# A change to a kernel

A Trainium2 kernel in raw Bass. Each change is traced through the code before it is run; then its result is given, and at the end why.

## The inputs

The reference program's inputs, by name, type and shape:

~~~text
L0_attn_x: float32 [16, 256, 128]
L0_attn_Wq: float32 [128, 128]
L0_attn_Wk: float32 [128, 128]
L0_attn_Wv: float32 [128, 128]
L0_attn_Wbeta: float32 [64, 128]
L0_attn_bbeta: float32 [64]
L0_attn_Wmix: float32 [64, 128]
L0_attn_bmix: float32 [64]
L0_attn_Wout: float32 [128, 128]
L0_attn_bout: float32 [128]
L0_attn_ln_g: float32 [128]
L0_attn_ln_b: float32 [128]
L0_ffn_Wr: float32 [8, 128]
L0_ffn_W1: float32 [8, 128, 512]
L0_ffn_b1: float32 [8, 512]
L0_ffn_W2: float32 [8, 512, 128]
L0_ffn_b2: float32 [8, 128]
L0_ffn_fw1: float32 [128, 512]
L0_ffn_fb1: float32 [512]
L0_ffn_fw2: float32 [512, 128]
L0_ffn_fb2: float32 [128]
L1_attn_decay: float32 [16]
L1_attn_Wq: float32 [128, 128]
L1_attn_Wv: float32 [128, 128]
L1_attn_Wg: float32 [128, 128]
L1_attn_Wo: float32 [128, 128]
L1_attn_ln_gamma: float32 [128]
L1_attn_ln_beta: float32 [128]
L1_ffn_wqkv: float32 [2, 128, 1536]
L1_ffn_q_scale: float32 [2, 64]
L1_ffn_k_scale: float32 [2, 64]
L1_ffn_wo: float32 [2, 512, 128]
L1_ffn_ln_g: float32 [2, 128]
L1_ffn_ln_b: float32 [2, 128]
L1_ffn_w1: float32 [2, 128, 682]
L1_ffn_b1: float32 [2, 682]
L1_ffn_w2: float32 [2, 341, 128]
L1_ffn_b2: float32 [2, 128]
~~~

## The kernel

This version passes the check below. Parts that the changes do not touch are left out, as marked.

~~~python
from collections import namedtuple
from contextlib import ExitStack
import concourse.bass as bass
from concourse import mybir
F32 = mybir.dt.float32
BF16 = mybir.dt.bfloat16
F32R = mybir.dt.float32r
ALU = mybir.AluOpType
ACT = mybir.ActivationFunctionType
AX = mybir.AxisListType
P = 128
NSEQ, SEQ = 16, 256
T = NSEQ * SEQ
CH = 512
NCH = T // CH
SPC = CH // SEQ
# ... lines 17 to 26 left out
DEPTH, HEADS, DH, WIN = 2, 8, 64, 64
INNER = HEADS * DH
NB = INNER // P
# ... lines 30 to 39 left out
def chunk(c):
    return bass.ds(c * CH, CH)
class Kernel:
    def __init__(self, nc, dram, out, ctx):
        self.nc, self.dram, self.out, self.ctx = nc, dram, out, ctx
        self.started, self.turned, self.stored, self.weights_in = (
            ctx.enter_context(nc.semaphore(n)) for n in ("started", "tiles_turned", "tiles_stored", "weights_in"))
# ... lines 47 to 50 left out
        self.ps = [ctx.enter_context(nc.psum_tensor(f"bank{i}", [P, CH], F32)) for i in range(8)]
# ... lines 52 to 67 left out
    k.XT = k.sb("XT", [P, T])
    k.H = k.sb("H", [P, T + CH])
# ... lines 70 to 78 left out
def store(k):
    nc = k.nc
    of = k.out.rearrange("b t d -> (b t) d").rearrange("(n p) d -> p n d", p=P)
    with ExitStack() as ctx:
        tok = k.sb("tok_out", [P, NT, P], ctx=ctx)
        sem = lambda n: ctx.enter_context(nc.semaphore(n))
        total, written = map(sem, ("total", "y_written"))
# ... lines 86 to 88 left out
        def _(dve):
            for q in range(NCH):
                cols = slice(q * CH, (q + 1) * CH)
                nc.vector.tensor_tensor(k.XT[:, cols], k.XT[:, cols], k.H[:, cols], ALU.add).then_inc(total, 1)
        @block.tensor
        def _(pe):
            for n in range(NT):
# ... lines 96 to 98 left out
                t = nc.tensor.transpose(k.ps[(n // 4) % 2][:, (n % 4) * P:(n % 4 + 1) * P],
                                        k.XT[:, n * P:(n + 1) * P], k.const["ident"][:])
# ... lines 101 to 103 left out
        def _(act):
            for q in range(NCH):
                act.wait_ge(turned, q + 1)
                nc.scalar.activation(tok[:, 4 * q:4 * q + 4, :], k.ps[q % 2][:].rearrange("p (a b) -> p a b", a=4),
                                     ACT.Copy).then_inc(copied, 1)
# ... lines 109 to 114 left out
EARLY = 24
ROW = P + 2
Routes = namedtuple("Routes", "lg pr oh1 oh2 oh val eq mx sm rs p1 p2 v over one fb slot elig")
# ... lines 118 to 124 left out
def route_chances(dve, x, n, step):
    step(dve.tensor_reduce(x.sm, x.pr, AX.X, ALU.add))
    step(dve.reciprocal(x.rs, x.sm))
    step(dve.tensor_tensor(x.pr, x.pr, wide_column(x.rs, n), ALU.mult))
def route_top_value(k, dve, x, n, n0, step, top):
    index = k.const["iota8"][:, n0:n0 + n, :]
    step(dve.tensor_reduce(top, x.pr, AX.X, ALU.max))
    step(dve.tensor_tensor(x.eq, x.pr, wide_column(top, n), ALU.is_equal))
    step(dve.tensor_tensor(x.val, x.eq, index, ALU.mult))
# ... lines 134 to 137 left out
def route_top(k, dve, x, n, n0, step, top, hot):
    route_top_value(k, dve, x, n, n0, step, top)
    route_top_place(k, dve, x, n, n0, step, hot)
def eligible(nc, x, e, n, before, elig_r):
    nc.vector.tensor_tensor(x.elig, x.oh[:, :, e], x.fb, ALU.is_gt).then_inc(elig_r, 1)
    nc.vector.wait_ge(elig_r, 2 * e + 1)
    nc.vector.tensor_tensor_scan(before[:, 1:n + 1], x.one, x.elig, 0.0, ALU.mult, ALU.add).then_inc(elig_r, 1)
# ... lines 145 to 148 left out
def share_sum(dve, x, step):
    step(dve.tensor_tensor(x.sm, x.p1, x.p2, ALU.add))
    step(dve.tensor_scalar(x.sm, x.sm, 1e-9, None, ALU.max))
def share_out(k, dve, x, n, n0, step):
    tiles = slice(n0, n0 + n)
    step(dve.reciprocal(x.rs, x.sm))
    dve.tensor_tensor(k.share[:, 0, tiles], x.p1, x.rs, ALU.mult)
    return dve.tensor_tensor(k.share[:, 1, tiles], x.p2, x.rs, ALU.mult)
def late_logits(k, n):
    at = (n - EARLY) * NE
    return k.nc.tensor.matmul(k.ps[7][:, at:at + NE], k.H[:, n * P:(n + 1) * P], k.const["wr"][:], start=True, stop=True)
# ... lines 160 to 163 left out
def route_places(k, dve, x, n, n0, bank, step, placed):
    tiles = slice(n0, n0 + n)
    step(dve.tensor_tensor(x.val, bank[:, 0:NE * n].rearrange("p (e n) -> p n e", n=n), k.const["slotbase"][:, tiles, :], ALU.add))
    for c, hot in enumerate((x.oh1, x.oh2)):
        step(dve.tensor_tensor(x.eq, x.val, hot, ALU.mult))
        step(dve.tensor_reduce(x.slot, x.eq, AX.X, ALU.add))
        dve.scalar_tensor_tensor(k.dst[:, c, tiles], x.fb, float(NE * CAP), x.slot, ALU.mult, ALU.add).then_inc(placed, 1)
        dve.wait_ge(placed, c + 1)
    step(dve.tensor_copy(k.fbb[:, tiles], x.fb))
def linear_attention(k, w):
    nc, ps = k.nc, k.ps
    with ExitStack() as big:
# ... lines 176 to 186 left out
        with ExitStack() as ctx:
# ... lines 188 to 192 left out
            sem = lambda n: ctx.enter_context(nc.semaphore(n))
            const_in = sem("const_in")
            k.first_spent = const_in.num
            ident_in, gate_in = sem("ident_in"), sem("gate_weights_in")
            x_in = [sem(f"x_in{q}") for q in range(NCH)]
            stats_r, mean_r, logged, rstd_r, normed, x_turned, x_kept, h_turned, h_kept = map(sem, (
                "tok_stats_r", "tok_mean_r", "tok_logged", "tok_rstd_r", "tok_normed_r", "x_turned", "x_kept", "h_turned", "h_kept"))
            diff, logits, gates, clipped, emptied, wout_mm = map(sem, (
# ... lines 201 to 225 left out
            def _(pe):
# ... lines 227 to 240 left out
                def gate(c):
# ... lines 242 to 245 left out
                    for m in range(M0):
                        nc.tensor.matmul(ps[bank + m][:], w["wbeta"][:, m, :], k.H[:, chunk(c)], start=True, stop=True)
                    nc.tensor.matmul(ps[bank + 2][:], wmixd[:], k.H[:, chunk(c)], start=True, stop=True).then_inc(logits, 1)
# ... lines 249 to 264 left out
                nc.tensor.matmul(ps[BH][:, 0:1], k.const["centre"][:], w["vec0"][:, 4:5], start=True, stop=True).then_inc(wout_mm, 1)
            @block.scalar
            def _(act):
                nc.scalar.preload_act_table_set(LNEXP)
                act.wait_ge(k.started, 1)
                def keep_input(q):
                    act.wait_ge(x_turned, q + 1)
                    nc.scalar.activation(k.XT[:, chunk(q)], ps[BX][:], ACT.Copy).then_inc(x_kept, 1)
                def root(q):
                    r = rs[:, 4 * q:4 * q + 4]
                    act.wait_ge(mean_r, q + 1)
                    nc.scalar.activation(r, mv[:, 4 * q:4 * q + 4, 1:2].rearrange("p n o -> p (n o)"), ACT.Ln,
                                         bias=k.eps[:, 0:1]).then_inc(logged, 1)
                    act.wait_ge(logged, q + 1)
                    nc.scalar.activation(r, r, ACT.Exp, scale=-0.5).then_inc(rstd_r, 1)
                for q in range(NCH):
                    keep_input(q)
                    root(q)
# ... lines 283 to 285 left out
                for c in range(NCH):
                    bank = gate_bank(c)
                    act.wait_ge(logits, c + 1)
                    for m in range(M0):
                        nc.scalar.activation(beta[m][:, chunk(c)], ps[bank + m][:], ACT.Sigmoid,
                                             bias=w["vec0"][:, m:m + 1]).then_inc(gates, 1)
                    nc.scalar.activation(mix(0, c), ps[bank + 2][:], ACT.Sigmoid, bias=bd[:, 0:1]).then_inc(gates, 1)
                    nc.scalar.activation(mix(1, c), ps[bank + 2][:], ACT.Sigmoid, bias=bd[:, 1:2],
                                         scale=-1.0).then_inc(gates, 1)
                act.wait_ge(k.weights_in, 16 * len(SCAN_WEIGHTS))
            @block.vector
            def _(dve):
                nc.vector.memset(k.H[:, T:T + CH], 0.0)
# ... lines 299 to 309 left out
                def scale(q):
# ... lines 311 to 314 left out
                def keep_normed(q):
                    dve.wait_ge(h_turned, q + 1)
                    nc.vector.tensor_copy(k.H[:, chunk(q)], ps[BH][:]).then_inc(h_kept, 1)
                def clip(c):
                    dve.wait_ge(gates, 4 * c + 2)
                    for m in range(M0):
                        nc.vector.tensor_scalar(beta[m][:, chunk(c)], beta[m][:, chunk(c)], BMIN, BMAX,
# ... lines 322 to 324 left out
                scale(0)
# ... lines 326 to 330 left out
                nc.vector.tensor_tensor(bd[:, 0:1], w["vec0"][:, 2:3], w["vec0"][:, 3:4], ALU.subtract).then_inc(diff, 1)
                nc.vector.tensor_tensor(bd[:, 1:2], w["vec0"][:, 3:4], w["vec0"][:, 2:3], ALU.subtract).then_inc(diff, 1)
                for q in range(1, NCH):
                    scale(q)
# ... lines 335 to 346 left out
        with ExitStack() as ctx:
            buf = lambda n: k.sb(n, [P, CH], ctx=ctx)
            ka, kb, qa, qb, ek, eq, phk, phq = map(buf, ("ka", "kb", "qa", "qb", "ek", "eq", "phk", "phq"))
# ... lines 350 to 354 left out
            spread = rounded("spread_r", [P, D0, P])
            phk_parts = [rounded(f"phk_{part}", [P, CH]) for part in ("hi", "lo")]
            share_parts = [[rounded(f"phq_share_{part}{m}", [P, CH]) for m in range(M0)] for part in ("hi", "lo")]
# ... lines 358 to 363 stand in the diff
            column = lambda i: spent[:, (6 * NE + i) * EARLY:(6 * NE + i + 1) * EARLY]
            late_cols = k.sb("route_cols", [P, 5, EARLY], ctx=ctx)
            oh = k.sb("oh_early", [P, EARLY, NE], ctx=ctx)
# ... lines 367 to 369 left out
            sem = lambda n: ctx.enter_context(nc.semaphore(n))
            (k_mm, q_mm, v_mm, u_mm, den_mm, p_mm, sum_mm, rot, rope_sum, exped, plus1, phi, v_sb, k_scan, u_done, s_scan,
             t_done, kp_done, ln_den, rden, shared, mixed_r, eps_set, spread_r, phk_hi, phk_lo, share_hi, share_lo) = map(sem, (
                 "k_mm", "q_mm", "v_mm", "u_mm", "den_mm", "p_mm", "sum_mm", "rot", "rope_sum", "exped", "plus1", "phi", "v_sb",
                 "k_scan", "u_done", "s_scan", "t_done", "kp_done", "ln_den", "rden", "phq_shared", "phq_mixed", "deps_set",
                 "spread_made", "phk_hi", "phk_lo", "share_hi", "share_lo"))
# ... lines 376 to 381 stand in the diff
            k.scan_spent = counted.num
            BK, BKS, BR, BV, BO = 0, 1, 2, 3, 7
            NS = 2 * D0
# ... lines 385 to 390 left out
                    sp.dma_start(k.ys[q * 8 * P:(q + 1) * 8 * P, :].rearrange("(p t) w -> p t w", p=P),
                                 empty[:, 0:8, 0:P]).then_inc(k.cleared, 16)
                sp.wait_ge(k.cleared, 16 * N_CLEAR)
# ... lines 394 to 405 stand in the diff
                    nc.tensor.matmul(ps[BK][:], w["wq0"][:], k.H[:, chunk(c)], start=True, stop=True)
                    nc.tensor.matmul(ps[BKS][:], w["wq0s"][:], k.H[:, chunk(c)], start=True, stop=True).then_inc(q_mm, 1)
                def values(c):
                    if c > 0:
                        pe.wait_ge(ln_den, 2 * c)
                    nc.tensor.matmul(ps[BR][:], w["wv0"][:], k.H[:, chunk(c)], start=True, stop=True).then_inc(v_mm, 1)
                def keys_spread(c, d):
# ... lines 413 to 415 left out
                    for part in range(2):
                        m = nc.tensor.matmul(ps[BV + d][:], spread[:, d, :], phk_parts[part][:], start=(part == 0), stop=(part == 1))
                    m.then_inc(u_mm, 1)
                def denominator(c, m):
                    if m == 0:
                        if c > 1:
                            pe.wait_ge(logged2, c - 1)
                        else:
                            pe.wait_ge(v_sb, c + 1)
                    else:
                        pe.wait_ge(ln_den, 2 * c + 1)
                    pe.wait_ge(kp_done, 2 * c + m + 1)
                    nc.tensor.matmul(ps[BR][:], w["headsum"][:], K[m][:], start=True, stop=True).then_inc(den_mm, 1)
                def queries_spread(c, i):
# ... lines 430 to 434 left out
                    for part in range(2):
                        m = nc.tensor.matmul(ps[BV + i % 4][:], spread[:, i // 2, :], share_parts[part][i % 2][:],
                                             start=(part == 0), stop=(part == 1))
                    m.then_inc(p_mm, 1)
                def summed(c, i):
                    pe.wait_ge(t_done, NS * c + i + 1)
                    if i == 0 and c > 0:
                        pe.wait_ge(z_done, c)
                    nc.tensor.matmul(ps[BO][:], wout[:], TT[i % 4][:], start=(i == 0), stop=(i == NS - 1)).then_inc(sum_mm, 1)
                def z_variance(c):
                    pe.wait_ge(squared1, c + 1)
# ... lines 446 to 452 stand in the diff
                def x_centre(c):
                    pe.wait_ge(resid, c + 1)
# ... lines 455 to 470 stand in the diff
                                             start=True, stop=True)
                    m.then_inc(lg_mm, 1)
# ... lines 473 to 479 stand in the diff
                                     start=False, stop=True).then_inc(counted, 1)
                def x_variance(c):
                    pe.wait_ge(squared2, c + 1)
                    pe.wait_ge(logged1, c + 1)
                    if c > 0:
                        pe.wait_ge(lg_sb, min(c, EARLY // 4))
                    nc.tensor.matmul(ps[BR][:], k.const["mean"][:], sq2[:], start=True, stop=True).then_inc(var2, 1)
                def turn_rows(q):
                    if q == 0:
                        pe.wait_ge(t_done, NS * NCH)
                        pe.wait_ge(normed2, EARLY // 4)
                    if q >= 4:
                        pe.wait_ge(tok_sb, q - 3)
                    for n in range(4 * q, 4 * q + 4):
                        t = nc.tensor.transpose(ps[BV + q % 4][:, (n % 4) * P:(n % 4 + 1) * P], k.H[:, n * P:(n + 1) * P],
# ... lines 495 to 529 stand in the diff
                        queries_spread(c, 5)
                        queries_spread(c, 6)
# ... lines 532 to 553 stand in the diff
                count_early(0)
                z_variance(c)
# ... lines 556 to 569 left out
                pe.wait_ge(z_done, NCH)
                pe.wait_ge(normed2, NCH - 1)
# ... lines 572 to 574 left out
            def _(act):
                nc.scalar.preload_act_table_set(LNEXP)
                act.wait_ge(eps_set, 1)
                def den_log(c, m):
                    act.wait_ge(den_mm, 2 * c + m + 1)
                    if c > 0:
                        act.wait_ge(shared, 2 * c + m - 1)
                    nc.scalar.activation(lden[m][:], ps[BR][:], ACT.Ln, bias=deps[:, 0:1]).then_inc(ln_den, 1)
                def inverse(c, m):
                    act.wait_ge(ln_den, 2 * c + m + 1)
                    nc.scalar.activation(lden[m][:], lden[m][:], ACT.Exp, scale=-1.0).then_inc(rden, 1)
                def share_high(c, m):
                    act.wait_ge(shared, 2 * c + m + 1)
                    if c > 0:
                        act.wait_ge(p_mm, NS * c + m - 1)
                    nc.scalar.activation(share_parts[0][m][:], mixed[m][:], ACT.Copy).then_inc(share_hi, 1)
                def key_high(c):
                    act.wait_ge(phi, 2 * c + 1)
                    if c > 0:
                        act.wait_ge(u_mm, 4 * c)
                    nc.scalar.activation(phk_parts[0][:], phk[:], ACT.Copy).then_inc(phk_hi, 1)
                def keep_values(c):
# ... lines 597 to 599 left out
                    nc.scalar.activation(vs[c % 2][:], ps[BR][:], ACT.Copy).then_inc(v_sb, 1)
                def exponent(c, which):
                    a, b, e = ((ka, kb, ek), (qa, qb, eq))[which]
                    act.wait_ge(rope_sum, 2 * c + 1 + which)
                    nc.scalar.activation(e[:], a[:], ACT.Exp).then_inc(exped, 1)
                    nc.scalar.activation(b[:], a[:], ACT.Copy, bias=1.0).then_inc(plus1, 1)
                def bias(c):
                    nc.scalar.activation(k.XT[:, chunk(c)], k.XT[:, chunk(c)], ACT.Identity, bias=w["vec0"][:, 6:7]).then_inc(biased, 1)
                def z_square(c):
                    act.wait_ge(z_done, c + 1)
                    nc.scalar.activation(sq1[:], z[:], ACT.Square).then_inc(squared1, 1)
                def keep_logits(c):
                    act.wait_ge(lg_mm, c + 1)
# ... lines 613 to 624 stand in the diff
                    if q == 0:
                        act.wait_ge(mixed_r, 2 * NCH)
                    act.wait_ge(turned, q + 1)
                    nc.scalar.activation(k.tok[:, 4 * q:4 * q + 4, 0:P], ps[BV + q % 4][:].rearrange("p (a b) -> p a b", a=4),
                                         ACT.Copy).then_inc(tok_sb, 1)
# ... lines 630 to 673 stand in the diff
            def _(dve):
                nc.vector.memset(deps[:], DEN_EPS).then_inc(eps_set, 1)
                nc.vector.tensor_copy(spread[:], w["spread"][:]).then_inc(spread_r, 1)
                nc.vector.memset(k.taken[:, :, 0:1], 0.0)
                cos, sin = w["rope0"][:, 0, :], w["rope0"][:, 1, :]
# ... lines 679 to 686 stand in the diff
                    dve.wait_ge(plus1, 2 * c + 1 + which)
                    if c > 0 and which == 0:
                        dve.wait_ge(phk_lo, c)
                    if c > 0 and which == 1:
                        dve.wait_ge(kp_done, 2 * c)
                        dve.wait_ge(mixed_r, 2 * c)
                    nc.vector.scalar_tensor_tensor(out[:], e[:], 1.0, x1[:], ALU.min, ALU.max).then_inc(phi, 1)
                def key_state(c, m):
                    dve.wait_ge(phi, 2 * c + 1)
                    if c > 0:
                        dve.wait_ge(den_mm, 2 * (c - 1) + m + 1)
                    nc.vector.tensor_tensor_scan(K[m][:], beta[m][:, chunk(c)], phk[:], 0.0, ALU.mult, ALU.add).then_inc(k_scan, 1)
                def outer(c, d):
                    dve.wait_ge(u_mm, 4 * c + d + 1)
                    dve.wait_ge(v_sb, c + 1)
                    nc.vector.tensor_tensor(ps[BV + d][:], ps[BV + d][:], vs[c % 2][:], ALU.mult).then_inc(u_done, 1)
                def state(c, i):
                    dve.wait_ge(u_done, 4 * c + i // 2 + 1)
                    nc.vector.tensor_tensor_scan(S[i][:], beta[i % 2][:, chunk(c)], ps[BV + i // 2][:], 0.0,
                                                 ALU.mult, ALU.add).then_inc(s_scan, 1)
                def term(c, i):
                    dve.wait_ge(p_mm, NS * c + i + 1)
                    dve.wait_ge(s_scan, NS * c + i + 1)
                    if NS * c + i >= 4:
                        dve.wait_ge(sum_mm, NS * c + i - 3)
# ... lines 712 to 720 stand in the diff
                    dve.wait_ge(biased, c + 1)
                    nc.vector.tensor_tensor(k.XT[:, chunk(c)], k.XT[:, chunk(c)], zg[:], ALU.add).then_inc(resid, 1)
                steps_done = [0]
                def step(ins):
                    steps_done[0] += 1
                    ins.then_inc(route_step, 1)
# ... lines 727 to 732 stand in the diff
                def expert_end(e):
# ... lines 734 to 795 stand in the diff
                route_top_value(k, nc.vector, x, EARLY, 0, step, x.p2)
                residual(c)
# ... lines 798 to 804 stand in the diff
                expert_end(1)
                expert_start(2)
                z_scale(c)
                x_add(c)
# ... lines 809 to 814 left out
                x_scale(c)
                expert_end(7)
                route_places(k, nc.vector, x, EARLY, 0, ps[BKS], step, placed)
            @block.gpsimd
            def _(pool):
                def key_dot(c, m):
                    pool.wait_ge(k_scan, 2 * c + m + 1)
                    pool.wait_ge(phi, 2 * c + 2)
# ... lines 823 to 832 left out
                    pool.wait_ge(phk_hi, c + 1)
                    nc.gpsimd.tensor_tensor(phk_parts[1][:], phk[:], phk_parts[0][:].bitcast(F32), ALU.subtract).then_inc(phk_lo, 1)
# ... lines 835 to 859 stand in the diff
                                      k.share[:, 0, 0:EARLY]).then_inc(tails, 1)
                nc.gpsimd.tensor_copy(k.tok[:, 0:EARLY, P + 1:P + 2].rearrange("p n o -> p (n o)").bitcast(mybir.dt.uint32),
# ... lines 862 to 882 left out
UNITS = 5
AMONG = (3, 4, 5, 6)
def routing(k, w, wide, slots):
    nc, ps = k.nc, k.ps
    with ExitStack() as ctx:
# ... lines 888 to 895 left out
        before = k.sb("before", [P, LATE + 1], BF16, ctx)
# ... lines 897 to 902 left out
        sem = lambda n: ctx.enter_context(nc.semaphore(n))
        (small_in, logit_mm, shifted, exped, route_step, elig_r, counted, turned, tok_sb, routed, tails, h_hi, h_lo,
         gelu, g_hi, g_lo, unit_mm, mask_mm, z_mm, mask_sb, z_r, added, placed) = map(sem, (
# ... lines 906 to 911 left out
        outer = lambda c: ps[1 + UNITS + c % 2]
        raw_in = [sem(f"raw_in{i}") for i in range(4)]
# ... lines 914 to 937 left out
        def _(pe):
# ... lines 939 to 961 left out
            def sums(c):
# ... lines 963 to 966 left out
                for j in range(NJ):
                    pe.wait_ge(g_lo, NJ * c + j + 1)
                    for a, b in PASSES:
                        o = nc.tensor.matmul(outer(c)[:], wide["w2e"][a][:, NE, j * P:(j + 1) * P],
# ... lines 971 to 976 left out
            for n in range(EARLY, NT):
                q = n // 4
                t = nc.tensor.transpose(row_bank(q)[:, (n % 4) * P:(n % 4 + 1) * P], k.H[:, n * P:(n + 1) * P],
# ... lines 980 to 1025 left out
        def _(act):
            def rounded(i):
                n, e = pieces[i]
                act.wait_ge(raw_in[i % 4], 16 * (i // 4 + 1))
                nc.scalar.activation(wide[n][0][:, e, :], raw[:, i % 4, :], ACT.Copy).then_inc(w_hi, 1)
            def rows(q):
                act.wait_ge(turned, q - EARLY // 4 + 1)
                nc.scalar.activation(tok[:, 4 * q:4 * q + 4, 0:P], row_bank(q)[:].rearrange("p (a b) -> p a b", a=4),
                                     ACT.Copy).then_inc(tok_sb, 1)
            def split_high(c):
                if c > 1:
                    act.wait_ge(unit_mm, NJ * (c - 1))
                nc.scalar.activation(Hp[0][:, c % 2, :], k.H[:, chunk(c)], ACT.Copy).then_inc(h_hi, 1)
# ... lines 1039 to 1050 left out
            for i in range(NCH + 1):
                if i < NCH:
                    for j in range(NJ):
# ... lines 1054 to 1057 left out
                        nc.scalar.activation(G[:, j, :], inner(u)[:], ACT.Gelu, bias=w["b1e"][:, NE, j:j + 1]).then_inc(gelu, 1)
# ... lines 1059 to 1063 left out
                if i > 0:
# ... lines 1065 to 1068 left out
                    nc.scalar.activation(WE, ps[0][:], ACT.Copy).then_inc(mask_sb, 1)
        @block.vector
        def _(dve):
# ... lines 1072 to 1087 left out
            def split_low(c):
                dve.wait_ge(h_hi, c + 1)
                V.tensor_tensor(Hp[1][:, c % 2, :], k.H[:, chunk(c)], Hp[0][:, c % 2, :].bitcast(F32),
# ... lines 1091 to 1100 left out
            route_top(k, V, x, LATE, EARLY, step, x.p1, x.oh1)
            step(V.scalar_tensor_tensor(x.pr, x.oh1, -2.0, x.pr, ALU.mult, ALU.add))
            route_top(k, V, x, LATE, EARLY, step, x.p2, x.oh2)
            step(V.tensor_tensor(x.oh, x.oh1, x.oh2, ALU.add))
# ... lines 1105 to 1113 left out
            for i in range(NCH + 1):
# ... lines 1115 to 1129 left out
                if i > 0:
# ... lines 1131 to 1133 left out
                    V.scalar_tensor_tensor(outer(c)[:], outer(c)[:], w["b2e"][:, NE:NX], WE,
                                           ALU.add, ALU.mult).then_inc(z_r, 1)
                    dve.wait_ge(z_r, c + 1)
                    V.tensor_tensor(k.XT[:, chunk(c)], outer(c)[:], k.XT[:, chunk(c)], ALU.add).then_inc(added, 1)
def expert_layers(k, w, wide, slots, Y, y_in):
    nc, ps = k.nc, k.ps
    with ExitStack() as ctx:
# ... lines 1141 to 1146 left out
        sem = lambda n: ctx.enter_context(nc.semaphore(n))
# ... lines 1148 to 1151 left out
        S = len(STEPS)
# ... lines 1153 to 1216 left out
        def _(act):
# ... lines 1218 to 1223 left out
            def finish(s):
# ... lines 1225 to 1228 left out
                nc.scalar.activation(Yf[:, s % 2, 0:nt * P], ps[4 + s % 2][:, 0:nt * P], ACT.Identity,
                                     bias=w["b2e"][:, e:e + 1]).then_inc(y_sb, 1)
            split_high(0)
            for i in range(S + 1):
                if i + 1 < S:
                    split_high(i + 1)
                if i < S:
                    e, t0, nt = STEPS[i]
                    for j in range(NJ):
# ... lines 1238 to 1240 left out
                        nc.scalar.activation(G[:, j, 0:nt * P], ps[j][:, 0:nt * P], ACT.Gelu,
                                             bias=w["b1e"][:, e, j:j + 1]).then_inc(gelu, 1)
# ... lines 1243 to 1284 left out
def combine(k, Y, y_in):
    nc, ps = k.nc, k.ps
    with ExitStack() as ctx:
        sem = lambda n: ctx.enter_context(nc.semaphore(n))
        summed_pool, summed_dve, turned, resid = map(sem, ("pair_sum_pool", "pair_sum_dve", "pair_turned", "resid_e"))
# ... lines 1290 to 1373 left out
def prepare_split(k, l, raw, pool):
# ... lines 1375 to 1385 left out
    for i in range(2):
        scale = raw["qks"][:, i, :].rearrange("p (o d) -> p o d", o=1).to_broadcast([P, 2 * SPC, DH])
# ... lines 1388 to 1392 left out
def retention(k):
    nc, ps = k.nc, k.ps
    with ExitStack() as ctx:
# ... lines 1396 to 1403 left out
        sem = lambda n: ctx.enter_context(nc.semaphore(n))
        dec_r, v_mm, q_mm, g_mm, h_r, state, y_r, gm_r, gate_act, gate_r, ygm_r, yg_r, o_mm, resid, normed = map(
            sem, ("dec_r", "v1_mm", "q1_mm", "g1_mm", "h1_r", "state1", "y1_r", "gm1_r", "gate_act",
                  "gate1_r", "ygm1_r", "yg1_r", "o1_mm", "resid1", "x1_normed"))
        centred, squared, var = ([sem(f"{n}_r{i}") for i in range(3)] for n in ("centred", "squared", "var"))
        root_r = [sem(f"root_r{i}") for i in range(3)]
        BX, BVAR, BV, BQ, BG, BO = (0, 5, 7), 1, 2, 3, 4, 6
# ... lines 1411 to 1482 left out
        def _(act):
# ... lines 1484 to 1491 left out
            def root(i, c):
                act.wait_ge(root_r[i], 2 * c + 1)
                nc.scalar.activation(rs[i][:], rs[i][:], ACT.Exp, scale=-0.5).then_inc(root_r[i], 1)
# ... lines 1495 to 1536 left out
        def _(dve):
# ... lines 1538 to 1548 left out
            def scale(c):
# ... lines 1550 to 1578 left out
            def residual(c):
                dve.wait_ge(o_mm, c + 1)
                nc.vector.tensor_tensor(k.XT[:, chunk(c)], ps[BO][:], k.XT[:, chunk(c)], ALU.add).then_inc(resid, 1)
            def x_scale(c):
                dve.wait_ge(root_r[2], 2 * c + 2)
                nc.vector.tensor_tensor(k.H[:, chunk(c)], ps[BX[2]][:], rs[2][:], ALU.mult).then_inc(normed, 1)
# ... lines 1585 to 1606 left out
def shift_tokens(k, done, dst, cols):
    first, last = shifted_views(k, cols)
# ... lines 1609 to 1613 left out
RING = 4
# ... lines 1615 to 1617 left out
def local_layer(k, l, shared):
    here = lambda g: chunk(g - l * NCH)
    G0, G1, L = l * NCH, (l + 1) * NCH, l + 1
    nc, ps = k.nc, k.ps
    with ExitStack() as big:
# ... lines 1623 to 1627 left out
        with ExitStack() as ctx:
# ... lines 1629 to 1634 left out
            QK = [k.sb(f"QK{l}_{i}", [P, 2 * NB, CH], ctx=ctx) for i in range(2)]
# ... lines 1636 to 1647 left out
            BX, BS, BT, BO = (0, 1), (2, 3), (4, 5), (6, 7)
# ... lines 1649 to 1670 left out
            def _(pool):
# ... lines 1672 to 1682 left out
                def scale_keys(c, par, t):
# ... lines 1684 to 1687 left out
                    scale = rn[:, par, t, HEADS:2 * HEADS].rearrange("p (h o) -> p h o", o=1)
                    nc.gpsimd.tensor_tensor(x, x, scale.to_broadcast([P, HEADS, DH]), ALU.mult).then_inc(normed, 1)
                def scale_weights(c, p):
                    wait_alone(k, pool, rden_r, NPAIR * c + p + 1)
                    x = W[:, p % RING, :].rearrange("p (a b) -> p a b", a=4)
                    scale = rden[:, p % RING, :].rearrange("p (a o) -> p a o", o=1)
# ... lines 1694 to 1736 left out
            def _(pe):
# ... lines 1738 to 1776 left out
                def scores(c, par, p):
# ... lines 1778 to 1782 left out
                    for blk, tiles in enumerate((slice(0, 2), slice(0, 2), slice(2, 0, -1), slice(2, 4))):
                        for i in range(2):
                            rows = slice(DH * i, DH * (i + 1))
                            o = s * SEQ + blk * WIN
                            keys = QK[par][rows, NB + b, s * SEQ:(s + 1) * SEQ].rearrange("p (a w) -> p a w", w=WIN)[:, tiles, :]
# ... lines 1788 to 1942 left out
            def _(dve):
                nc.vector.memset(sums[:, :, :, 1:2], CLIP2)
                nc.vector.memset(lnb[:], 0.5 * LN_SHIFT * 0.6931471805599453).then_inc(made, 1)
                def rotate(g, t):
                    n, i = NTILE * g + t, t % 2
                    for qk in range(2):
                        dve.wait_ge(squared, 2 * n + qk + 1)
                        need(dve, turned, 2 * n - 2 - qk)
                        x = ps[BX[(t + qk) % 2]][:].rearrange("p (o h d) -> p o h d", o=1, d=DH).to_broadcast([P, 2, HEADS, DH])
                        y = tab[:, qk, 2 * (t % SPC):2 * (t % SPC) + 2, :].rearrange("p c (o d) -> p c o d", o=1)
                        nc.vector.tensor_tensor(R[:, i, qk, :, :].rearrange("p c (h d) -> p c h d", d=DH), x,
                                                y.to_broadcast([P, 2, HEADS, DH]), ALU.mult).then_inc(rotated, 1)
# ... lines 1955 to 2021 left out
        with ExitStack() as ctx:
# ... lines 2023 to 2034 left out
            BX, BV, BO = (0, 1), 2, 3
# ... lines 2036 to 2131 left out
            def _(act):
# ... lines 2133 to 2143 left out
                def gelus(pair, i, j):
# ... lines 2145 to 2149 left out
                    nc.scalar.activation(U[0:rows, i, j, :], g_bank(n)[0:rows, :], ACT.Gelu,
                                         bias=w["vec2"][0:rows, V_B1G + j:V_B1G + j + 1]).then_inc(gelu, 1)
# ... lines 2152 to 2178 left out
            def _(dve):
# ... lines 2180 to 2203 left out
                def residual(pair, i):
                    c = first(pair) + i
                    dve.wait_ge(x_mm, c + 1)
                    nc.vector.scalar_tensor_tensor(k.H[:, here(c)], ps[BO][:], w["vec2"][:, V_B2:V_B2 + 1],
                                                   k.H[:, here(c)], ALU.add, ALU.add).then_inc(resid, 1)
# ... lines 2209 to 2247 left out
def constants():
# ... lines 2249 to 2262 left out
    cos, sin = np.cos(fr).astype(f)[:, d % half].T, np.sin(fr).astype(f)[:, d % half].T
    sin = sin * np.where(d < half, -1, 1).astype(f)[:, None]
    c["rope0"] = np.stack([np.tile(cos, SPC), np.tile(sin, SPC)], 1)
    spread = np.zeros((P, D0, P), f)
# ... lines 2267 to 2281 left out
    scale = np.power(base[None, :], ((t - SEQ // 2) / f(WIN // 2))[:, None])
# ... lines 2283 to 2288 left out
def layouts(a):
# ... lines 2290 to 2305 left out
    add = lambda x, y: np.concatenate([x, y[None]], 0)
# ... lines 2307 to 2336 left out
~~~

## The check

Each version is built for the chip and then run in the instruction-level simulator with its race detector on. The run must end, and the outputs must be finite and agree with the reference within bounds. A version can fail by a data race, a semaphore race, a deadlock, NaN or inf, wrong values, a read of memory that it has not written, or a refusal by the build. The simulator fills memory that was never written with NaN and refuses most reads of bytes that still belong to an earlier tile. The race detector takes semaphore waits and drains, with what follows from them, as order. Queue order serves between TensorE's matmuls and transposes, except in the row-tile case below; on another engine it does not order a compute instruction's write after an earlier compute instruction's read, whatever the distance. It also counts as data races, when nothing orders them, two engines on one PSUM bank and 32-partition quadrant, reads included; two matmuls from different row tiles of one tiling mode into one bank and quadrant; and two Pool instructions in which different Q7 cores both read or both write the same 16 partitions, the cores being counted from each operand's start partition. A wait on an engine's compute instruction covers its earlier compute instructions. Most reads of SBUF or PSUM bytes last written under another tensor's name are refused, padding included.

## Change 1, to the kernel above

~~~diff
--- before.py
+++ after.py
@@ -358,6 +358,7 @@
             lden = [buf(f"lden{m}") for m in range(M0)]
             TT = [buf(f"T{i}") for i in range(4)]
             z, zg, sq1, sq2, rs1, rs2 = map(buf, ("z0", "zg0", "z0_sq", "x0_sq", "z0_rs", "x0_rs"))
+            centred = w["spread"][:].rearrange("p a b -> p (a b)")
             deps = k.sb("deps", [P, 1], ctx=ctx)
             spent = empty[:].rearrange("p a b -> p (a b)")
             wide_view = lambda i: spent[:, i * EARLY * NE:(i + 1) * EARLY * NE].rearrange("p (n e) -> p n e", e=NE)
@@ -376,6 +377,7 @@
             (z_done, squared1, var1, logged1, rstd1, scaled, biased, resid, centred2, squared2, var2, logged2, rstd2,
              normed2) = map(sem, ("z_done", "z_squared", "z_var", "z_logged", "z_rstd", "z_scaled", "x_biased", "resid0",
                                   "x_centred", "x_squared", "x_var", "x_logged", "x_rstd", "x_normed"))
+            z_gained, q_swapped, q_sin, centred_sb = map(sem, ("z_gained", "q_swapped_sb", "q_sin", "x_centred_sb"))
             lg_mm, lg_sb, route_step, shifted, share_set, tails, placed, turned, tok_sb, elig_r, counted = map(sem, (
                 "early_logits", "logits_sb", "early_step", "early_shifted", "early_shares", "early_tails", "early_placed",
                 "early_turned", "early_rows_sb", "early_elig", "early_counted"))
@@ -394,12 +396,14 @@
             @block.tensor
             def _(pe):
                 def keys(c):
-                    if c > 0:
+                    if c > 2:
+                        pe.wait_ge(centred_sb, c - 2)
+                    elif c > 0:
                         pe.wait_ge(rot, 2 * c)
-                    if c > 2:
-                        pe.wait_ge(normed2, c - 2)
                     nc.tensor.matmul(ps[BK][:], w["wk0"][:], k.H[:, chunk(c)], start=True, stop=True)
                 def keys_swapped(c):
+                    if c > 0:
+                        pe.wait_ge(q_swapped, c)
                     nc.tensor.matmul(ps[BKS][:], w["wk0s"][:], k.H[:, chunk(c)], start=True, stop=True).then_inc(k_mm, 1)
                 def queries(c):
                     pe.wait_ge(rot, 2 * c + 1)
@@ -446,7 +450,7 @@
                     if c + 2 < NCH:
                         pe.wait_ge(v_sb, c + 3)
                     elif c + 1 < NCH:
-                        pe.wait_ge(lg_sb, EARLY // 4)
+                        pe.wait_ge(ln_den, 2 * NCH)
                     else:
                         pe.wait_ge(logged2, c)
                     nc.tensor.matmul(ps[BR][:], k.const["mean"][:], sq1[:], start=True, stop=True).then_inc(var1, 1)
@@ -455,16 +459,13 @@
                     if c + 2 < NCH:
                         pe.wait_ge(rot, 2 * (c + 2) + 2)
                     else:
-                        pe.wait_ge(normed2, c)
+                        pe.wait_ge(centred_sb, c)
                     nc.tensor.matmul(ps[BK][:], k.const["centre"][:], k.XT[:, chunk(c)], start=True, stop=True).then_inc(centred2, 1)
                 def router(c):
                     if c == 0:
                         pe.wait_ge(k.late_in, 16 * N_LATE)
                     pe.wait_ge(normed2, c + 1)
-                    if c + 1 < EARLY // 4:
-                        pe.wait_ge(logged1, c + 2)
-                    else:
-                        pe.wait_ge(ln_den, 2 * NCH)
+                    pe.wait_ge(logged1, c + 2)
                     for t in range(4):
                         n = 4 * c + t
                         m = nc.tensor.matmul(ps[BR][:, t * NE:(t + 1) * NE], k.H[:, n * P:(n + 1) * P], k.const["wr"][:],
@@ -473,7 +474,7 @@
                 def count_early(e):
                     cols = slice(e * EARLY, (e + 1) * EARLY)
                     if e == 0:
-                        pe.wait_ge(rot, 2 * NCH)
+                        pe.wait_ge(q_swapped, NCH)
                     pe.wait_ge(elig_r, 2 * e + 2)
                     nc.tensor.matmul(ps[BKS][:, cols], k.const["tri"][:], elig[:], start=True, stop=False)
                     nc.tensor.matmul(ps[BKS][:, cols], k.const["ones"][:], k.taken[:, e, 0:EARLY],
@@ -495,35 +496,29 @@
                                                 k.const["ident"][:])
                     t.then_inc(turned, 1)
                 pe.wait_ge(spread_r, 1)
-                for c in range(-1, NCH):
-                    last, now, more = 0 < c, 0 <= c, c + 1 < NCH
-                    if now:
-                        denominator(c, 1)
-                    if last:
-                        summed(c - 1, 6)
-                    if more:
-                        keys(c + 1)
-                    if last:
-                        summed(c - 1, 7)
+                for c in range(-2, NCH):
+                    last, now, more = 0 < c, 0 <= c, 0 <= c + 1 < NCH
                     if more:
                         keys_swapped(c + 1)
+                    if last:
+                        summed(c - 1, 5)
+                        summed(c - 1, 6)
+                        summed(c - 1, 7)
                     if now:
                         keys_spread(c, 3)
                     if more:
                         values(c + 1)
                         queries(c + 1)
-                    if c == EARLY // 4 + 1:
-                        router(c - 2)
                     if last:
                         z_variance(c - 1)
                     if now:
                         queries_spread(c, 0)
                         queries_spread(c, 1)
-                        summed(c, 0)
                         queries_spread(c, 2)
-                    if 1 < c and c - 1 < EARLY // 4:
+                    if 1 < c and c - 2 < EARLY // 4:
                         router(c - 2)
                     if now:
+                        summed(c, 0)
                         summed(c, 1)
                         queries_spread(c, 3)
                         queries_spread(c, 4)
@@ -532,22 +527,26 @@
                     if last:
                         x_centre(c - 1)
                     if now:
+                        summed(c, 2)
                         queries_spread(c, 7)
-                        summed(c, 2)
                     if last:
                         x_variance(c - 1)
                     if more:
                         keys_spread(c + 1, 0)
                     if now:
                         summed(c, 3)
+                    if more:
+                        denominator(c + 1, 0)
+                    if now:
                         summed(c, 4)
                     if more:
                         keys_spread(c + 1, 1)
-                        denominator(c + 1, 0)
+                        denominator(c + 1, 1)
                         keys_spread(c + 1, 2)
-                    if now:
-                        summed(c, 5)
+                    if c + 2 < NCH:
+                        keys(c + 2)
                 c = NCH - 1
+                summed(c, 5)
                 summed(c, 6)
                 summed(c, 7)
                 turn_rows(0)
@@ -613,12 +612,30 @@
                     if c == 0:
                         act.wait_ge(k.cleared, 16 * N_CLEAR)
                     nc.scalar.activation(spent[:, 4 * c * NE:4 * (c + 1) * NE], ps[BR][:, 0:4 * NE], ACT.Copy).then_inc(lg_sb, 1)
+                def gain(c):
+                    act.wait_ge(z_done, c + 1)
+                    if c > 0:
+                        act.wait_ge(resid, c)
+                    nc.scalar.activation(zg[:], z[:], ACT.Copy, scale=w["vec0"][:, 5:6]).then_inc(z_gained, 1)
+                def keep_swapped(c):
+                    act.wait_ge(q_mm, c + 1)
+                    if c > 0:
+                        act.wait_ge(phi, 2 * c)
+                    nc.scalar.activation(qb[:], ps[BKS][:], ACT.Copy).then_inc(q_swapped, 1)
+                def keep_centred(c):
+                    act.wait_ge(centred2, c + 1)
+                    if c > 0:
+                        act.wait_ge(normed2, c)
+                    nc.scalar.activation(centred, ps[BK][:], ACT.Copy).then_inc(centred_sb, 1)
                 def x_square(c):
                     act.wait_ge(centred2, c + 1)
                     nc.scalar.activation(sq2[:], ps[BK][:], ACT.Square).then_inc(squared2, 1)
-                def root(c, var, logged, rstd, r):
+                def root_log(c, var, logged, r, read):
                     act.wait_ge(var, c + 1)
+                    if c > 0:
+                        act.wait_ge(read, c)
                     nc.scalar.activation(r[:], ps[BR][:], ACT.Ln, bias=k.eps[:, 0:1]).then_inc(logged, 1)
+                def root_exp(c, logged, rstd, r):
                     act.wait_ge(logged, c + 1)
                     nc.scalar.activation(r[:], r[:], ACT.Exp, scale=-0.5).then_inc(rstd, 1)
                 def keep_rows(q):
@@ -630,44 +647,54 @@
                 for c in range(-1, NCH):
                     last, now, more = 0 < c, 0 <= c, c + 1 < NCH
                     if now:
-                        inverse(c, 0)
-                        bias(c)
-                        den_log(c, 1)
                         inverse(c, 1)
                         share_high(c, 0)
+                        share_high(c, 1)
+                    if last:
+                        z_square(c - 1)
                     if more:
                         keep_values(c + 1)
+                    if last:
+                        gain(c - 1)
+                    if more:
+                        keep_swapped(c + 1)
+                    if last:
+                        root_log(c - 1, var1, logged1, rs1, scaled)
+                        root_exp(c - 1, logged1, rstd1, rs1)
+                    if more:
+                        exponent(c + 1, 0)
+                    if 1 < c and c - 2 < EARLY // 4:
+                        keep_logits(c - 2)
                     if now:
-                        share_high(c, 1)
-                    if c == EARLY // 4 + 1:
-                        keep_logits(c - 2)
-                    if last:
-                        z_square(c - 1)
-                        root(c - 1, var1, logged1, rstd1, rs1)
+                        bias(c)
                     if c == EARLY // 4 + 1:
                         act.wait_ge(shifted, 1)
                         nc.scalar.activation(x.pr, x.pr, ACT.Exp).then_inc(exped, 1)
-                    if more:
-                        exponent(c + 1, 0)
-                    if 1 < c and c - 1 < EARLY // 4:
-                        keep_logits(c - 2)
                     if more:
                         key_high(c + 1)
                         exponent(c + 1, 1)
                     if last:
                         x_square(c - 1)
-                        root(c - 1, var2, logged2, rstd2, rs2)
+                        keep_centred(c - 1)
+                        root_log(c - 1, var2, logged2, rs2, normed2)
                     if more:
                         den_log(c + 1, 0)
+                    if last:
+                        root_exp(c - 1, logged2, rstd2, rs2)
+                    if more:
+                        inverse(c + 1, 0)
+                        den_log(c + 1, 1)
                 c = NCH - 1
                 z_square(c)
                 keep_rows(0)
-                root(c, var1, logged1, rstd1, rs1)
+                root_log(c, var1, logged1, rs1, scaled)
+                root_exp(c, logged1, rstd1, rs1)
                 keep_rows(1)
                 keep_rows(2)
                 x_square(c)
                 keep_rows(3)
-                root(c, var2, logged2, rstd2, rs2)
+                root_log(c, var2, logged2, rs2, normed2)
+                root_exp(c, logged2, rstd2, rs2)
                 keep_rows(4)
                 keep_rows(5)
             @block.vector
@@ -679,8 +706,9 @@
                 def rotate(c, which):
                     mm, a, b = ((k_mm, ka, kb), (q_mm, qa, qb))[which]
                     dve.wait_ge(mm, c + 1)
-                    nc.vector.tensor_tensor(a[:], ps[BK][:], cos, ALU.mult)
-                    nc.vector.tensor_tensor(b[:], ps[BKS][:], sin, ALU.mult).then_inc(rot, 1)
+                    if which == 0:
+                        nc.vector.tensor_tensor(b[:], ps[BKS][:], sin, ALU.mult)
+                    nc.vector.tensor_tensor(a[:], ps[BK][:], cos, ALU.mult).then_inc(rot, 1)
                 def features(c, which):
                     e, x1, out = ((ek, kb, phk), (eq, qb, phq))[which]
                     dve.wait_ge(exped, 2 * c + 1 + which)
@@ -712,9 +740,12 @@
                     nc.vector.tensor_tensor(TT[i % 4][:], ps[BV + i % 4][:], S[i][:], ALU.mult).then_inc(t_done, 1)
                 def residual(c):
                     dve.wait_ge(sum_mm, NS * (c + 1))
+                    if c > 0:
+                        dve.wait_ge(z_gained, c)
                     nc.vector.scalar_tensor_tensor(z[:], ps[BO][:], bout[:, 0:1], k.H[:, chunk(c)], ALU.add, ALU.add).then_inc(z_done, 1)
                 def z_scale(c):
                     dve.wait_ge(rstd1, c + 1)
+                    dve.wait_ge(resid, c)
                     nc.vector.scalar_tensor_tensor(zg[:], z[:], w["vec0"][:, 5:6], rs1[:], ALU.mult, ALU.mult).then_inc(scaled, 1)
                 def x_add(c):
                     dve.wait_ge(scaled, c + 1)
@@ -727,6 +758,7 @@
                     dve.wait_ge(route_step, steps_done[0])
                 def x_scale(c):
                     dve.wait_ge(rstd2, c + 1)
+                    dve.wait_ge(normed2, c)
                     nc.vector.tensor_tensor(k.H[:, chunk(c)], ps[BK][:], rs2[:], ALU.mult).then_inc(normed2, 1)
                 def expert_start(e):
                     eligible(nc, x, e, EARLY, k.taken[:, e, :], elig_r)
@@ -734,62 +766,57 @@
                     over(nc, x, e, EARLY, ps[BKS], step, counted)
                 for c in range(-1, NCH):
                     last, now, more = 0 < c, 0 <= c, c + 1 < NCH
+                    if now:
+                        outer(c, 0)
                     if last:
                         term(c - 1, 7)
-                    if 1 < c:
-                        x_scale(c - 2)
                     if now:
+                        state(c, 0)
                         state(c, 1)
                         outer(c, 1)
                         state(c, 2)
+                        state(c, 3)
                         outer(c, 2)
-                        state(c, 3)
-                    if last:
-                        residual(c - 1)
                     if more:
                         rotate(c + 1, 0)
                     if now:
+                        state(c, 4)
+                    if last:
+                        residual(c - 1)
+                    if now:
+                        state(c, 5)
                         outer(c, 3)
-                        state(c, 4)
-                        state(c, 5)
+                        state(c, 6)
+                    if more:
+                        rotate(c + 1, 1)
+                    if now:
+                        term(c, 0)
+                        term(c, 1)
+                        state(c, 7)
+                        term(c, 2)
                     if c == EARLY // 4 + 1:
                         dve.wait_ge(lg_sb, EARLY // 4)
                         route_shift(nc.vector, x, EARLY, step, shifted)
                     if more:
-                        rotate(c + 1, 1)
-                    if now:
-                        term(c, 0)
-                        state(c, 6)
-                        term(c, 1)
-                        state(c, 7)
-                        term(c, 2)
-                    if last:
-                        z_scale(c - 1)
-                    if more:
                         features(c + 1, 0)
-                    if last:
-                        x_add(c - 1)
+                        key_state(c + 1, 0)
                     if now:
                         term(c, 3)
                         term(c, 4)
                     if more:
-                        key_state(c + 1, 0)
                         features(c + 1, 1)
                         key_state(c + 1, 1)
-                    if now:
-                        term(c, 5)
                     if c == EARLY // 4 + 1:
                         dve.wait_ge(exped, 2 * NCH + 1)
                         route_chances(nc.vector, x, EARLY, step)
                         dve.wait_ge(k.late_in, 16 * N_LATE)
-                    if more:
-                        outer(c + 1, 0)
+                    if now:
+                        term(c, 5)
+                    if c == EARLY // 4 + 1:
+                        route_top_value(k, nc.vector, x, EARLY, 0, step, x.p1)
                     if now:
                         term(c, 6)
-                    if more:
-                        state(c + 1, 0)
                 c = NCH - 1
-                route_top_value(k, nc.vector, x, EARLY, 0, step, x.p1)
                 term(c, 7)
                 route_top_place(k, nc.vector, x, EARLY, 0, step, x.oh1)
                 step(nc.vector.scalar_tensor_tensor(x.pr, x.oh1, -2.0, x.pr, ALU.mult, ALU.add))
@@ -798,7 +825,6 @@
                 route_top_place(k, nc.vector, x, EARLY, 0, step, x.oh2)
                 step(nc.vector.tensor_tensor(x.oh, x.oh1, x.oh2, ALU.add))
                 expert_start(0)
-                x_scale(c - 1)
                 expert_end(0)
                 expert_start(1)
                 share_sum(nc.vector, x, step)
@@ -835,25 +861,50 @@
                 def rope(c, which):
                     a, b = ((ka, kb), (qa, qb))[which]
                     pool.wait_ge(rot, 2 * c + 1 + which)
+                    if which == 1:
+                        pool.wait_ge(q_sin, c + 1)
                     nc.gpsimd.tensor_tensor(a[:], a[:], b[:], ALU.add).then_inc(rope_sum, 1)
                 def weigh(c, m):
                     pool.wait_ge(phi, 2 * c + 2)
                     nc.gpsimd.tensor_tensor(mixed[m][:], phq[:], mix(m, c), ALU.mult).then_inc(mixed_r, 1)
+                def swapped_sine(c):
+                    pool.wait_ge(q_swapped, c + 1)
+                    nc.gpsimd.tensor_tensor(qb[:], qb[:], w["rope0"][:, 1, :], ALU.mult).then_inc(q_sin, 1)
+                def z_scale(c):
+                    pool.wait_ge(z_gained, c + 1)
+                    pool.wait_ge(rstd1, c + 1)
+                    nc.gpsimd.tensor_tensor(zg[:], zg[:], rs1[:], ALU.mult).then_inc(scaled, 1)
+                def x_add(c):
+                    pool.wait_ge(scaled, c + 1)
+                    pool.wait_ge(biased, c + 1)
+                    nc.gpsimd.tensor_tensor(k.XT[:, chunk(c)], k.XT[:, chunk(c)], zg[:], ALU.add).then_inc(resid, 1)
+                def x_scale(c):
+                    pool.wait_ge(centred_sb, c + 1)
+                    pool.wait_ge(rstd2, c + 1)
+                    nc.gpsimd.tensor_tensor(k.H[:, chunk(c)], centred, rs2[:], ALU.mult).then_inc(normed2, 1)
                 for c in range(-1, NCH):
-                    now, more = 0 <= c, c + 1 < NCH
+                    last, now, more = 0 < c, 0 <= c, c + 1 < NCH
                     if now:
                         divide(c, 0)
                         divide(c, 1)
                         share_low(c, 0)
                         share_low(c, 1)
+                    if 1 < c:
+                        x_scale(c - 2)
                     if more:
                         rope(c + 1, 0)
+                        swapped_sine(c + 1)
                         rope(c + 1, 1)
+                    if last:
+                        z_scale(c - 1)
+                        x_add(c - 1)
+                    if more:
                         key_low(c + 1)
                         key_dot(c + 1, 0)
                         key_dot(c + 1, 1)
                         weigh(c + 1, 0)
                         weigh(c + 1, 1)
+                x_scale(NCH - 2)
                 pool.wait_ge(share_set, 1)
                 pool.wait_ge(mixed_r, 2 * NCH)
                 nc.gpsimd.tensor_copy(k.tok[:, 0:EARLY, P:P + 1].rearrange("p n o -> p (n o)"),
~~~

### Trace

**Step 1. The hunks.**
- `centred`: a flat view of `w["spread"]`, no allocation.
- Four semaphores: `z_gained`, `q_swapped`, `q_sin`, `centred_sb`.
- PE `keys`, `keys_swapped`, `z_variance`, `x_centre`, `router`, `count_early`: new waits for banks BK=0, BKS=1 and BR=2.
- PE loop runs from -2; `keys` moves one trip ahead, `summed(5)` one trip back, and both denominators sit together.
- ACT gains `gain`, `keep_swapped`, `keep_centred`; `root` is split and waits for its reader; the loop is reordered.
- DVE `rotate(c,1)` no longer reads BKS; `residual`, `z_scale`, `x_scale` get waits; the loop is reordered.
- Pool takes the sine product, `z_scale`, `x_add` and `x_scale` for chunks 0..6.

**Step 2. New operands.** `centred` must be [P, 512]. Banks BV..BV+3 and `NS * c` with eight terms give D0=4, so 4*128=512. Pool's operands are `qb`, `w["rope0"]`, `zg`, `rs1`, `XT`, `centred`, `rs2` and `H`, all SBUF, so the rule that GpSimd cannot touch PSUM holds. The ACT scale in `gain` is a [P,1] column; the Trainium skill's ScalarE page allows a pointer scale. Every new op starts at partition 0, so each Q7 core keeps its own partitions.

**Step 3. Can `centred` overwrite spread weights still being read?** The reader is DVE's `tensor_copy(spread[:], w["spread"][:])`, which increments `spread_r`. PE begins with `pe.wait_ge(spread_r, 1)`, and `keep_centred` waits for `centred2` from a later PE instruction. That orders them. For c>0, `act.wait_ge(normed2, c)` covers Pool's read in `x_scale(c-1)`.

**Step 4. Bank BK.** NCH=8.
- Trip -2 issues `keys(0)`. Trip -1 issues `queries(0)` after rot 1, then `keys(1)` after rot 2, which is `rotate(0,1)`.
- Trip 0: `keys(2)` waits for rot 4.
- Trip 1: `x_centre(0)` waits for rot 6, hence `rotate(2,1)`; `keys(3)` waits for `centred_sb` 1, and that covers ACT's earlier `x_square(0)`.
- Trip 6: `x_centre(5)` waits for rot 16; there is no `keys(8)`.
- Trip 7: `x_centre(6)` waits for `centred_sb` 6. The tail's `x_centre(7)` waits for 7.

DVE reads BK for the last `x_scale` after `rstd2` 8, which follows the ACT square.

**Step 5. Bank BKS.** `rotate(c,0)` reads BKS first and increments on the following BK read, so `queries(c)` at rot 2c+1 covers both. `keep_swapped(c)` reads after `q_mm` c+1, and `keys_swapped(c+1)` waits for `q_swapped` c+1. `count_early(0)` waits for 8. No two engines meet in the bank.

**Step 6. Bank BR.** The order in trip c is values(c+1), z_variance(c-1), router(c-2), x_variance(c-1), denominator(c+1,0), denominator(c+1,1).
- Trip 3: values(4) waits for ln_den 8, z_variance(2) for v_sb 5, router(1) for logged1 3, x_variance(2) for lg_sb 2, denominator(4,0) for logged2 3, denominator(4,1) for ln_den 9. Each names the read just before it.
- Trip 7: there are no values; z_variance(6) waits for ln_den 16, router(5) for logged1 7, x_variance(6) for lg_sb 6.
- Tail: z_variance(7) waits for logged2 7.
- Trip 0: denominator(1,0) waits for v_sb 2, which fits because no variance ran.

**Step 7. `qb`.** Could `keep_swapped(c)` overwrite `qb` under `features(c-1,1)`? That read gives phi 2c, and `act.wait_ge(phi, 2 * c)` waits for it. `swapped_sine` waits for `q_swapped`, and `rope(c,1)` for `q_sin`, so the same-engine read after write is fenced. ACT's later write of `qb` follows `rope_sum`. `eq` is covered by the same phi wait. `kb` is rewritten by DVE after `key_state(c-1,·)` waited for phi, and `qa` after `features` waited for plus1.

**Step 8. `z`, `zg`, `rs1`, `rs2`.** `residual(c)` waits for `z_gained` c; `gain(c-1)` follows `z_square(c-1)` on ACT, so both reads are covered. `gain(c)` waits for resid c, the previous `x_add`. `root_log` waits for `scaled` c or `normed2` c, the readers of the old roots. In the tail, DVE's `z_scale(7)` waits for resid 7 before writing `zg`. `scaled`, `resid` and `normed2` are handed from Pool to DVE only after Pool's seventh increment, so no wait can be met by the other engine's increment.

**Step 9. DVE scans.** Does reordering let `state(c,i)` write S[i] under `term(c-1,i)`? `residual(c-1)` waits for `sum_mm` 8c, which covers all terms before states 5, 6 and 7. For states 0..4 the order comes through `u_mm` and the waits of `keys_spread`; those lines are left out. The printed counts remain consistent, and `state` still increments in the order 0..7. `phk` is rewritten only after `plus1`, which follows Pool's earlier `key_dot` wait on `k_scan`.

**Step 10. Is there a cycle?** A middle trip c=3:
- PE `keys_swapped(4)` needs `q_swapped` 4, made in ACT trip 2. `summed(2,7)` needs `term(2,7)`, which DVE reaches after `outer(3,0)`, whose spread was issued in PE trip 2.
- DVE `rotate(4,0)` needs k_mm 5, then `residual(2)` needs sum_mm 24 and z_gained 2. Both are available.
- ACT passes its high parts, `z_square(2)`, `keep_values(4)`, `gain(2)`, `keep_swapped(4)`; q_mm 5 follows rot 9, ahead of `residual` on DVE.
- Pool `x_scale(1)` needs centred_sb 2 and rstd2 2, both from ACT trip 2. It then feeds `router(1)`, and `rope` feeds `exponent(4,0)`.
- `summed(3,0)` needs z_done 3. `term(3,4)` needs sum_mm 25, and `term(3,6)` needs 27, issued after `x_centre(2)`; that waits on resid 3 and rot 10, neither behind that term.
- Both denominators need kp_done 9 and 10, from features and key states placed before `term(3,5)`. `keys_spread(4,1)` can then wait for `term(3,5)`.

The ring closes nowhere.

**Step 11. First and last trips.** Trip -1 makes keys, values, queries, both denominators and both logs without needing a term. In trip 7, DVE waits for lg_sb 6 after `term(7,2)`; PE reaches `router(5)` after `queries_spread(7,2)`, and normed2 6 comes from Pool's `x_scale(5)` in that trip. ACT waits for `shifted` only after `keep_logits(5)`. Pool ends with `x_scale(6)`, giving normed2 7, which the last `root_log` and DVE's `x_scale(7)` need. `residual(7)` needs z_gained 7, from ACT trip 7.

**Step 12. Values.** `z*gain*rs1` keeps its factors. The sine product on a copied BKS equals the former one, and `centred*rs2` equals `ps[BK]*rs2`. `H` chunk c is rewritten after `z_done` and the centre matmul, past every projection from it.

**Step 13. Weighing.** No printed line yields a fault. The riskiest new access is ACT's write of `qb` in `keep_swapped`, closed by `act.wait_ge(phi, 2 * c)`; next is `centred` over `w["spread"]`, closed by `spread_r`. What remains is in left-out lines: the waits of `keep_values`, `keys_spread` and `queries_spread`, and the semaphore bookkeeping through `counted.num`. The forecast is a pass.

Verdict before the run: it passes the check (chance of passing: 82 in 100).

### Result

The version passed the check. It also gave the right result on a Trainium2 chip.

## Why change 1 passed

A near version failed with a data race:

~~~text
RaceCondition: Single-core race (core 0)
WRITE(x0_rs) without proper synchronization with prior op READ(x0_rs) which is Pool instruction #124, but this WRITE is only synchronized with Pool instructions through #123.
Prior Instruction I-2860 :  PL TensorTensor wait:S[x_rstd]>=7 out=[dt.float32@H_set+3072:[[4608, 128], [1, 512]]] in=[dt.float32@spread_set:[[512, 128], [1, 512]], dt.float32@x0_rs_set:[[512, 128], [1, 512]]] op=AluOpType.mult  update:S[x_normed]++1
[cut]
~~~

From that version to this one:

~~~diff
--- before.py
+++ after.py
@@ -631,6 +631,8 @@
                     act.wait_ge(centred2, c + 1)
                     nc.scalar.activation(sq2[:], ps[BK][:], ACT.Square).then_inc(squared2, 1)
-                def root_log(c, var, logged, r):
+                def root_log(c, var, logged, r, read):
                     act.wait_ge(var, c + 1)
+                    if c > 0:
+                        act.wait_ge(read, c)
                     nc.scalar.activation(r[:], ps[BR][:], ACT.Ln, bias=k.eps[:, 0:1]).then_inc(logged, 1)
                 def root_exp(c, logged, rstd, r):
@@ -658,5 +660,5 @@
                         keep_swapped(c + 1)
                     if last:
-                        root_log(c - 1, var1, logged1, rs1)
+                        root_log(c - 1, var1, logged1, rs1, scaled)
                         root_exp(c - 1, logged1, rstd1, rs1)
                     if more:
@@ -675,5 +677,5 @@
                         x_square(c - 1)
                         keep_centred(c - 1)
-                        root_log(c - 1, var2, logged2, rs2)
+                        root_log(c - 1, var2, logged2, rs2, normed2)
                     if more:
                         den_log(c + 1, 0)
@@ -686,5 +688,5 @@
                 z_square(c)
                 keep_rows(0)
-                root_log(c, var1, logged1, rs1)
+                root_log(c, var1, logged1, rs1, scaled)
                 root_exp(c, logged1, rstd1, rs1)
                 keep_rows(1)
@@ -692,5 +694,5 @@
                 x_square(c)
                 keep_rows(3)
-                root_log(c, var2, logged2, rs2)
+                root_log(c, var2, logged2, rs2, normed2)
                 root_exp(c, logged2, rstd2, rs2)
                 keep_rows(4)
~~~

The place most easily broken is `rs2` at the end. `x_scale` for chunks 0 to 6 moved to Pool, so ACT's `root_log` overwrites `rs2` while another engine may still read it. Inside the loop `keep_centred(c)` precedes that write and waits `act.wait_ge(normed2, c)`. The tail has no `keep_centred(7)`. There `act.wait_ge(read, c)`, with `read` as `normed2` and c=7, keeps the order.

The near version lacked that line. Its message names the Pool read of `x0_rs` waiting for `x_rstd` 7 and writing `H` at +3072 = 6*512: `x_scale(6)`. The writer is cut; likely it is `root_log(7, var2, ...)`.

The kernel before the change had `x_centre(7)` wait for `normed2` 7, which reached ACT through `centred2` 8. Now `x_centre(7)` waits for `centred_sb` 7, which says nothing of Pool's read.

The `scaled` wait guards `rs1`. In the tail `rs1` is also ordered by resid 7, `x_centre(6)` and `x_square(6)`, and in the loop by `gain`.

The rule, from the check and the message: a write after another engine's read needs a semaphore path covering that read. The skill's overview also calls unsynced concurrent access a real hazard. The near version on a chip: not run.

The trace in hindsight. The forecast was right. Step 8 decided it: "`root_log` waits for `scaled` c or `normed2` c", with step 11 adding that Pool's last `x_scale` gives normed2 7, "which the last `root_log`" needs. Step 13 ranked `qb` and `centred` as the riskiest and missed that the tail drops `keep_centred`, so that `rs2` hangs on one wait.

Step 9 rested on left-out lines for states 0 to 4. Printed ones serve: `term(c-1,7)` waits for sum_mm 8c-4, covering terms 0 to 3; `outer(c,2)`, ahead of `state(c,4)`, waits for u_mm 4c+3, whose `keys_spread(c,2)` PE issues behind `summed(c-1,4)`. Step 10's "can then wait for `term(3,5)`" also guessed at a hidden wait. The pass settles both for the simulator, and the chip run gave right results.

To carry over. When a buffer's reader moves to another engine, check the buffer's next write in the peeled tail separately: there the loop's neighbouring call whose wait covered the read may be missing, and a replaced wait on a third engine may no longer carry that order.
